# A change to a kernel

A Trainium2 kernel in Tile for eight cores. Each change is traced through the code before it is run; then its result is given, and at the end why.

## The inputs

From the reference program:

~~~python
kernel_name = 'mk_metaformer_d1_conv_nchw256_43d981'
~~~

The reference program's inputs, by name, type and shape, before any split over the cores:

~~~text
x: bfloat16 [4, 256, 64, 64]
L0_conv_w_off0: bfloat16 [27, 256, 3, 3]
L0_conv_b_off0: bfloat16 [27]
L0_conv_w0: bfloat16 [256, 256, 3, 3]
L0_conv_b0: bfloat16 [256]
L0_conv_w_off1: bfloat16 [27, 256, 3, 3]
L0_conv_b_off1: bfloat16 [27]
L0_conv_w1: bfloat16 [256, 256, 3, 3]
L0_conv_b1: bfloat16 [256]
L0_conv_w_off2: bfloat16 [27, 256, 3, 3]
L0_conv_b_off2: bfloat16 [27]
L0_conv_w2: bfloat16 [256, 256, 3, 3]
L0_conv_b2: bfloat16 [256]
L0_ffn_gate_w: bfloat16 [256, 8]
L0_ffn_gate_b: bfloat16 [8]
L0_ffn_W1: bfloat16 [8, 256, 512]
L0_ffn_b1: bfloat16 [8, 512]
L0_ffn_W2: bfloat16 [8, 512, 256]
L0_ffn_b2: bfloat16 [8, 256]
~~~

## The kernel

This version passes the check below. Parts that the changes do not touch are left out, as marked.

~~~python
import numpy as np
import ml_dtypes
import concourse.bass as bass
import concourse.tile as tile
from concourse import mybir
from concourse.kernels import custom_comms
from concourse.kernels.custom_comms.mesh import tile_mesh_allgather_device
BF = mybir.dt.bfloat16
F32 = mybir.dt.float32
I32 = mybir.dt.int32
ACT = mybir.ActivationFunctionType
ALU = mybir.AluOpType
AX = mybir.AxisListType
TOK = 2048
CH = 512
ST = 256
NS = 8
ORDER = (0, 7, 1, 6, 2, 5, 3, 4)
LA = 3
CAP = 64
LAG = 4
PAIRS = [[0, 1], [2, 3], [4, 5], [6, 7]]
def input_shard_spec():
    return {"x": (("core_a", "core_b"), None, None, None)}
def geom(layer):
    if layer == 0:
        rows, cols, halo, pitch = 12, 10, 4, 66
        ws, step = [8] + [4] * 13 + [6], 4
    else:
        rows, cols, halo, pitch = 6, 10, 2, 66
        ws, step = [10] + [8] * 7, 8
    blocks, x0 = [], -1
    for i, w in enumerate(ws):
        blocks.append((x0, w, i * step))
        x0 += w
    return rows, cols, halo, pitch, step, blocks
REACH = (3 * 63 / 64, 63 / 64, 63 / 64)
ROW_B, ROW_P, ROW_C, KROWS = 96, 97, 105, 106
P = 4 * 64 + 4
P2 = 2 * 64 + 4
F2 = 9 * P2
def constants():
    su = np.zeros((KROWS, 2, 3, 128), np.float32)
# ... lines 44 to 49 left out
    for k in range(9):
        g, a = divmod(k, 3)
        for r in range(32):
            col = 32 * a + r
            ch = 2 * k + 1 if r < 16 else 2 * k
            b27[ch, g * 128 + col] = 1
            for j in range(3):
                su[32 * j + ch, :, g, col] = 1
            for v in range(2):
                su[ROW_P + 4 * v + (a if r < 16 else 3), v, g, col] = 1
            if r < 16:
                su[ROW_C, :, g, col] = -r
                sm[ROW_C, g, col] = 40.0
            else:
                su[ROW_C, :, g, col] = (g - 1) - (r - 16)
                b27[18 + k, 384 + g * 96 + col] = 1
# ... lines 66 to 102 left out
def kernel(tc, ins, outs):
# ... lines 104 to 121 left out
    IW = 67
    GF = [nc.dram_tensor(f"image{i}", [IW * IW, 256], BF) for i in range(3)]
    LF = [nc.dram_tensor(f"rows{i}", [TOK, 256], BF) for i in range(3)]
    AF = [nc.dram_tensor(f"both{i}", [2 * TOK, 256], BF) for i in range(3)]
    HB = [geom(i)[2] * 64 for i in range(3)]
    PT = [geom(i)[3] for i in range(3)]
    HALO = [geom(i)[2] for i in range(3)]
    Lx = [nc.dram_tensor(f"lrow{i}", [(32 + 2 * HALO[i]) * PT[i], 256], BF) for i in range(3)]
    EE = [None] + [nc.dram_tensor(f"edge{i}", [6 * HB[i], 256], BF) for i in (1, 2)]
    SND = [None] + [nc.dram_tensor(f"send{i}", [2 * HB[i], 256], BF) for i in (1, 2)]
    Hd = [nc.dram_tensor(f"hat{j}", [32, 2 * F2], BF) for j in range(4)]
    cw_d = [nc.dram_tensor(f"cwd{c}", [16, CH], BF) for c in range(4)]
    from contextlib import ExitStack
    with tc.sbuf_pool(name="const", bufs=1) as cp, tc.sbuf_pool(name="keep", bufs=1) as kp, \
            tc.psum_pool(name="ps", bufs=1) as pp:
        def pst(shape, dt, tag, bufs):
            return pp.tile(shape, dt, name=tag, tag=tag, bufs=bufs)
# ... lines 139 to 141 left out
        call = cp.tile([128, cbuf.shape[1]], BF, name="call")
        nc.sync.dma_start(out=call[:], in_=c_all[:, :])
        x_c = kp.tile([128, 2, TOK], BF, name="x_c")
        xv = ins["x"].rearrange("b (cc p) h w -> p cc (b h w)", p=128)
        xh = kp.tile([128, 2, 256], BF, name="xh")
        nc.sync.dma_start(out=xh[:], in_=xv[:, :, bass.ds(32 * 64 - half * 256, 256)])
        nc.sync.dma_start(out=x_c[:, :, 0:CH], in_=xv[:, :, bass.ds(half * TOK, CH)])
        woraw0 = cp.tile([27, 2304], BF, name="woraw0")
# ... lines 150 to 152 left out
        side = cp.tile([128, 2], F32, name="side")
        nc.sync.dma_start(out=side[:], in_=c_side[bass.ds(half * 128, 128), :])
        def cst(n):
            a, b, r = coff[n]
            return call[0:r, a:b]
# ... lines 158 to 163 left out
        hi = vp.tile([KROWS, TOK], BF, name="hi")
        mhalf = cp.tile([128, 4], F32, name="mhalf")
        nc.vector.memset(mhalf[:], -0.5)
        zer = cp.tile([128, F2 // 2], BF, name="zer")
# ... lines 168 to 170 left out
        amax = cp.tile([114, 3, ST], BF, name="amax")
        nc.vector.memset(amax[96:114], 0.0)
        hrow = HALO[0] * PT[0]
        l0 = Lx[0][:, :]
        nc.gpsimd.dma_start(out=hi[96:106, :], in_=c_pos[:, :])
        nc.gpsimd.dma_start(out=bass.AP(l0.tensor, l0.offset + 64 * 256, [[66 * 256, 40], [1, 512]]), in_=zer[0:40, 0:512])
        for j in range(4):
            nc.gpsimd.dma_start(out=Hd[j][:, :].rearrange("r (q f) -> (r q) f", q=4), in_=zer[:])
        def late_zeros():
            for i in (1, 2):
                l1 = Lx[i][:, :]
                nc.gpsimd.dma_start(out=bass.AP(l1.tensor, l1.offset + 64 * 256, [[66 * 256, 36], [1, 512]]), in_=zer[0:36, 0:512])
                for b0 in (0, 5):
                    nc.gpsimd.dma_start(out=EE[i][b0 * HB[i]:(b0 + 1) * HB[i], :], in_=zer[:, 0:256])
        WT, WO, SU, SM, BB = {}, {}, {}, {}, {}
        OFFW = {}
        def fetch_off_weights(i):
            if i == 0 and not OFFW:
                woraw = woraw0
            else:
                woraw = vp.tile([27, 2304], BF, name="woraw", tag="woraw")
                nc.sync.dma_start(out=woraw[:], in_=ins[f"L0_conv_w_off{i}"].rearrange("o c a b -> o (c a b)"))
            bo = vp.tile([27, 1], BF, name="bo", tag="bo", bufs=2)
            nc.sync.dma_start(out=bo[:], in_=ins[f"L0_conv_b_off{i}"].rearrange("(o u) -> o u", u=1))
            bb = vp.tile([128, 2], F32, name="bb", tag="bb", bufs=2)
            nc.gpsimd.dma_start(out=bb[:], in_=ins[f"L0_conv_b{i}"].rearrange("(oc p) -> p oc", p=128))
            OFFW[i] = woraw, bo, bb
        def load_off_weights(i):
            woraw, bo, bb = OFFW[i]
            wo = vp.tile([128, 2, 9, 32], BF, name="wo", tag="wo", bufs=2)
            nc.vector.memset(wo[:], 0.0)
            wv = woraw[:].rearrange("o (c k) -> o k c", k=9)
            for cc in range(2):
                ps = pst([128, 9, 32], BF, "tp", 2)
                for k in range(9):
                    nc.tensor.transpose(ps[:, k, 0:27], wv[:, k, cc * 128:(cc + 1) * 128], ident[0:27, 0:27])
                nc.vector.tensor_copy(wo[:, cc, :, 0:27], ps[:, :, 0:27])
                yield
            v = 0 if i == 0 else 1
            su = vp.tile([KROWS, 3 * 128], BF, name="su", tag="su", bufs=2)
            sm = vp.tile([KROWS, 3 * 96], BF, name="sm", tag="sm", bufs=2)
            nc.vector.tensor_copy(su[:], cst("su")[:, v * 384:(v + 1) * 384])
            nc.vector.tensor_copy(sm[:], cst("sm"))
            for dst, a, n in ((su, 0, 384), (sm, 384, 288)):
                pb = pst([1, 384], F32, "tp", 2)
                nc.tensor.matmul(pb[:, 0:n], bo[:], cst("b27")[:, a:a + n], start=True, stop=True)
                nc.vector.tensor_copy(dst[96:97, :], pb[:, 0:n])
                yield
            WO[i], SU[i], SM[i], BB[i] = wo, su, sm, bb
        WRAW = {}
        def fetch_conv_weights(i):
            WRAW[i] = wp_.tile([128, 2, 2304], BF, name="wraw", tag="wraw")
            nc.sync.dma_start(out=WRAW[i][:], in_=ins[f"L0_conv_w{i}"].rearrange("(oc p) c a b -> p oc (c a b)", p=128))
        def load_conv_weights(i):
            wraw = WRAW[i]
            wt = wp_.tile([128, 2, 9, 256], BF, name="wt", tag="wt", bufs=2)
            WT[i] = wt
            for cc in range(2):
                for k0 in range(0, 9, 3):
                    ps = pst([128, 3, 256], BF, "tp", 2)
                    for k in range(3):
                        for oc in range(2):
                            wv = wraw[:, oc, :].rearrange("o (c k) -> o k c", k=9)
                            nc.tensor.transpose(ps[:, k, oc * 128:(oc + 1) * 128], wv[:, k0 + k, cc * 128:(cc + 1) * 128], ident)
                    if cc == 0:
                        nc.vector.tensor_copy(wt[:, cc, k0:k0 + 3, :], ps[:])
                    else:
                        nc.scalar.copy(wt[:, cc, k0:k0 + 3, :], ps[:])
                    yield
        def ln_tok(pool, src, ntile, eps, tokbuf, tag="tp", bufs=2):
            mv = pool.tile([128, ntile, 2], F32, name="ln_mv", tag="ln_mv", bufs=3)
            rs = pool.tile([128, ntile], F32, name="ln_rs", tag="ln_rs", bufs=3)
            nm = pool.tile([128, ntile], F32, name="ln_nm", tag="ln_nm", bufs=3)
            ps = pst([128, ntile, 256], BF, tag, bufs)
            for t in range(ntile):
                for cc in range(2):
                    nc.tensor.transpose(ps[:, t, cc * 128:(cc + 1) * 128], src(cc, t), ident)
            yield
            st = pool.tile([128, ntile, 6], F32, name="ln_st", tag="ln_st", bufs=2)
            for t in range(ntile):
                nc.vector.bn_stats(st[:, t, :], ps[:, t, :])
            for t in range(ntile):
                nc.vector.bn_aggr(mv[:, t, :], st[:, t, :])
            nc.vector.tensor_scalar(rs[:], mv[:, :, 1], eps, None, ALU.add)
            nc.gpsimd.tensor_tensor(rs[:], rs[:], mhalf[:, 0:ntile], ALU.pow)
            yield
            nc.vector.scalar_tensor_tensor(nm[:], mv[:, :, 0], -1.0, rs[:], ALU.mult, ALU.mult)
            for t in range(ntile):
                nc.scalar.activation(tokbuf[:, t, :], ps[:, t, :], ACT.Identity, bias=nm[:, t:t + 1], scale=rs[:, t:t + 1])
        FC = {}
        FC[0] = wp_.tile([128, 2, 34, 64], BF, name="fc", tag="fc", bufs=2)
        tokh = vp.tile([128, 2, 256], BF, name="tokh")
        def put_rows(i, row, n, tile_, eng):
            for t in range(n):
                dst = Lx[i][:, :]
                eng.dma_start(out=bass.AP(dst.tensor, dst.offset + (row + 2 * t) * PT[i] * 256, [[PT[i] * 256, 2], [256, 64], [1, 256]]), in_=tile_[:, t, :])
        tokT = vp.tile([128, 2, 256], BF, name="tokT")
        tokB = vp.tile([128, 2, 256], BF, name="tokB")
        def norm_halo():
            yield from ln_tok(vp, lambda cc, t: xh[:, cc, t * 128:(t + 1) * 128], 2, 1e-6, tokh, "s", 4)
            nc.vector.tensor_scalar(tokT[:], tokh[:], side[:, 0:1], None, ALU.mult)
            nc.vector.tensor_scalar(tokB[:], tokh[:], side[:, 1:2], None, ALU.mult)
            put_rows(0, 0, 2, tokT, nc.sync)
            put_rows(0, 36, 2, tokB, nc.sync)
        def norm_strip(s_):
            tok = vp.tile([128, 2, 256], BF, name="tok", tag="tok", bufs=4)
            yield from ln_tok(vp, lambda cc, t: x_c[:, cc, s_ * ST + t * 128:s_ * ST + (t + 1) * 128], 2, 1e-6, tok, "s", 4)
            put_rows(0, 4 + 4 * s_, 2, tok, nc.sync)
            yield
            ps = pst([128, 2, 256], BF, "tp", 2)
            for t in range(2):
                for cc in range(2):
                    nc.tensor.transpose(ps[:, cc, t * 128:(t + 1) * 128], tok[:, t, cc * 128:(cc + 1) * 128], ident)
            nc.vector.tensor_copy(FC[0][:, :, 1 + 4 * s_:5 + 4 * s_, :], ps[:].rearrange("p cc (y x) -> p cc y x", x=64))
        HAL = {}
        def fetch_edges(i):
            hb = HB[i]
            hal = vp.tile([128, 256], BF, name="hal", tag="hal")
            nc.sync.dma_start(out=hal[0:64, :], in_=EE[i][bass.ds(half * (2 * hb) + hb - 64, 64), :])
            nc.sync.dma_start(out=hal[64:128, :], in_=EE[i][bass.ds(half * (2 * hb) + 3 * hb, 64), :])
            dst = Lx[i][:, :]
            for row, src in ((0, half * (2 * hb)), (34, half * (2 * hb) + 3 * hb)):
                nc.sync.dma_start(out=bass.AP(dst.tensor, dst.offset + row * PT[i] * 256, [[PT[i] * 256, 2], [1, 64 * 256]]),
                                  in_=EE[i][bass.ds(src, hb), :].rearrange("(y x) c -> y (x c)", x=64))
            HAL[i] = hal
        def edges(i):
            ps = pst([128, 2, 256], BF, "tp", 2)
            if i == 0:
                top, bot = ps[:, :, 64:128], ps[:, :, 128:192]
                for cc in range(2):
                    nc.tensor.transpose(ps[:, cc, 0:128], tokT[:, 1, cc * 128:(cc + 1) * 128], ident)
                    nc.tensor.transpose(ps[:, cc, 128:256], tokB[:, 0, cc * 128:(cc + 1) * 128], ident)
            else:
                top, bot = ps[:, :, 0:64], ps[:, :, 64:128]
                for cc in range(2):
                    nc.tensor.transpose(ps[:, cc, 0:128], HAL[i][:, cc * 128:(cc + 1) * 128], ident)
            nc.vector.tensor_copy(FC[i][:, :, 0, :], top)
            nc.vector.tensor_copy(FC[i][:, :, 33, :], bot)
        SS, WN, SAMP = {}, {}, {}
        cnt = [0]
        EX = {}
        def stage_a(i, s_):
            rows, cols, halo, pitch, step, blocks = geom(i)
            nb, wp = len(blocks), rows * cols
            fc, wo = FC[i], WO[i]
            sl = slice(s_ * ST, (s_ + 1) * ST)
            pso = pst([128, ST], F32, "b", 1)
            for kx in (1, 0, 2):
                dx = kx - 1
                xa, xb = max(0, -dx), 64 - max(0, dx)
                for cc in range(2):
                    for ky in range(3):
                        pv = pso[32 * ky:32 * ky + 32, :].rearrange("p (y x) -> p y x", x=64)
                        nc.tensor.matmul(pv[:, :, xa:xb], wo[:, cc, 3 * ky + kx, :],
                                         fc[:, cc, 4 * s_ + ky:4 * s_ + ky + 4, xa + dx:xb + dx],
                                         start=(kx == 1 and cc == 0), stop=(kx == 2 and cc == 1), skip_group_check=True)
            nc.scalar.copy(hi[0:96, sl], pso[0:96, :])
            yield
            yield
            H = vp.tile([96, 3, ST], BF, name="H", tag="H", bufs=3)
            a = vp.tile([114, 3, ST], BF, name="ha", tag="ha", bufs=2)
            m = vp.tile([96, 3, ST], BF, name="hm", tag="hm", bufs=2)
            hs_ = hi[:, sl]
            pu = pst([128, 2, ST], F32, "b", 1)
            for g in range(2):
                nc.tensor.matmul(pu[0:96, g, :], SU[i][:, g * 128:g * 128 + 96], hs_, start=True, stop=True)
            nc.scalar.activation(a[0:96, 0:2, :], pu[0:96], ACT.Abs)
            yield
            p2 = pst([128, 2, ST], F32, "b", 1)
            nc.tensor.matmul(p2[0:114, 0, :], SU[i][:, 256:370], hs_, start=True, stop=True)
            nc.tensor.matmul(p2[0:96, 1, :], SM[i][:, 192:288], hs_, start=True, stop=True)
            nc.scalar.activation(a[0:114, 2, :], p2[0:114, 0, :], ACT.Abs)
            nc.scalar.activation(m[:, 2, :], p2[0:96, 1, :], ACT.Sigmoid)
            yield
            pm = pst([128, 2, ST], F32, "b", 1)
            for g in range(2):
                nc.tensor.matmul(pm[0:96, g, :], SM[i][:, g * 96:(g + 1) * 96], hs_, start=True, stop=True)
            nc.scalar.activation(m[:, 0:2, :], pm[0:96], ACT.Sigmoid)
            nc.vector.tensor_scalar(H[:], a[0:96], 1.0, 0.0, ALU.subtract, ALU.min)
            yield
            nc.vector.tensor_tensor(H[:], H[:], m[:], ALU.mult)
            hd = Hd[cnt[0] % 4][:, :]
            cnt[0] += 1
            F = 9 * P
            def hap(off, ap):
                return bass.AP(hd.tensor, hd.offset + off, ap)
            for g in range(3):
                if i == 0:
                    nc.sync.dma_start(out=hap(3 * g * P, [[P + 1, 3], [F, 32], [1, ST]]), in_=H[:, g, :])
                else:
                    for h in range(2):
                        nc.sync.dma_start(out=hap(h * F2 + 3 * g * P2, [[P2 + 1, 3], [2 * F2, 32], [1, 128]]), in_=H[:, g, h * 128:(h + 1) * 128])
            nc.vector.tensor_tensor(amax[96:114, i, :], amax[96:114, i, :], a[96:114, 2, :], ALU.max)
            yield
            if i == 0:
                Ex = vp.tile([128, F], BF, name="Ex", tag="Ex", bufs=3)
                nc.sync.dma_start(out=Ex[0:wp, :], in_=hap(0, [[0, rows], [F, cols], [1, F]]))
                S = vp.tile([128, F], BF, name="S", tag="S", bufs=4)
                nc.sync.dma_start(out=S[0:wp, :], in_=hap(16 * F, [[F, rows], [0, cols], [1, F]]))
            else:
                Ex = vp.tile([128, F2], BF, name="Ex", tag="Ex", bufs=3)
                S = vp.tile([128, F2], BF, name="S", tag="S", bufs=4)
                for h in range(2):
                    nc.sync.dma_start(out=Ex[64 * h:64 * h + wp, :], in_=hap(h * F2, [[0, rows], [2 * F2, cols], [1, F2]]))
                    nc.sync.dma_start(out=S[64 * h:64 * h + wp, :], in_=hap((32 + 5 * h) * F2, [[2 * F2, rows], [0, cols], [1, F2]]))
                    for t in (Ex, S):
                        nc.sync.dma_start(out=t[64 * h + wp:64 * h + 64, :], in_=hap(0, [[2 * F2, 64 - wp], [1, F2]]))
            SS[i, s_], EX[i, s_] = S, Ex
        def windows(i, s_):
            rows, cols, halo, pitch, step, blocks = geom(i)
            nb, wp = len(blocks), rows * cols
            w = vp.tile([128, nb, 256], BF, name="win", tag="win", bufs=3)
            src = Lx[i][:, :]
            base = src.offset + 4 * s_ * pitch * 256
            for h in range(1 if i == 0 else 2):
                for r in range(rows):
                    a = 64 * h + cols * r
                    eng = nc.gpsimd if h == 0 else nc.sync
                    eng.dma_start(out=w[a:a + cols, :, :],
                                        in_=bass.AP(src.tensor, base + (2 * h + r) * pitch * 256, [[256, cols], [256 * step, nb], [1, 256]]))
            WN[i, s_] = w
        def stage_m(i, s_):
            rows, cols = geom(i)[0:2]
            wp, S = rows * cols, SS[i, s_]
            n = P if i == 0 else P2
            if i > 0:
                wp = 128
            for q in range(3):
                qs = slice(3 * n * q, 3 * n * (q + 1))
                nc.vector.tensor_tensor(S[0:wp, qs], EX[i, s_][0:wp, qs], S[0:wp, qs], ALU.mult)
                yield
        def stage_s(i, s_):
            rows, cols, halo, pitch, step, blocks = geom(i)
            wp = rows * cols
            samp = vp.tile([128, 2, 9, 264], BF, name="samp", tag="samp", bufs=2)
            SAMP[i, s_] = samp
            w, S = WN[i, s_], SS[i, s_]
            groups = []
            for bi, b in enumerate(blocks):
                if not groups or sum(x[1] for _, x in groups[-1]) + b[1] > 14:
                    groups.append([])
                groups[-1].append((bi, b))
            Sv = S[0:wp].rearrange("p (k t) -> p k t", k=9)
            for gr in groups:
                xs, nt = gr[0][1][0], sum(x[1] for _, x in gr)
                for cc in range(2):
                    ps = pst([128, CH], F32, "s", 4)
                    pv = ps[:, 0:36 * nt].rearrange("p (k y x) -> p k y x", y=4, x=nt)
                    for bi, (x0, nx, wx0) in gr:
                        rhs = Sv[:, :, x0 + 1:x0 + 2]
                        rhs = bass.AP(rhs.tensor, rhs.offset, [list(rhs.ap[0]), [P, 9], [64, 4], [1, nx]])
                        nc.tensor.matmul(pv[:, :, :, x0 - xs:x0 - xs + nx], w[0:wp, bi, cc * 128:(cc + 1) * 128], rhs, start=True, stop=True)
                    dst = samp[:, cc, :, :].rearrange("p k (y x) -> p k y x", x=66)[:, :, :, xs + 1:xs + 1 + nt]
                    if cc == 0:
                        nc.scalar.copy(dst, pv)
                    else:
                        nc.vector.tensor_copy(dst, pv)
                    yield
        def stage_s2(i, s_):
            rows, cols, halo, pitch, step, blocks = geom(i)
            wp = rows * cols
            samp = vp.tile([128, 2, 9, 264], BF, name="samp", tag="samp", bufs=2)
            SAMP[i, s_] = samp
            w, S = WN[i, s_], SS[i, s_]
            for lo, hi_ in ((0, 3), (3, 6), (6, 8)):
                xs, nt = blocks[lo][0], sum(b[1] for b in blocks[lo:hi_])
                pv = [[pst([128, CH], F32, "s", 4)[:, 0:18 * nt].rearrange("p (k y x) -> p k y x", y=2, x=nt) for h in range(2)] for cc in range(2)]
                for cc in range(2):
                    for bi in range(lo, hi_):
                        x0, nx, wx0 = blocks[bi]
                        for h in range(2):
                            rhs = S[64 * h:64 * h + wp, x0 + 1:x0 + 2]
                            rhs = bass.AP(rhs.tensor, rhs.offset, [list(rhs.ap[0]), [P2, 9], [64, 2], [1, nx]])
                            nc.tensor.matmul(pv[cc][h][:, :, :, x0 - xs:x0 - xs + nx], w[64 * h:64 * h + wp, bi, cc * 128:(cc + 1) * 128], rhs, start=True, stop=True)
                for cc in range(2):
                    for h in range(2):
                        dst = samp[:, cc, :, :].rearrange("p k (y x) -> p k y x", x=66)[:, :, 2 * h:2 * h + 2, xs + 1:xs + 1 + nt]
                        if h == 0:
                            nc.scalar.copy(dst, pv[cc][h])
                        else:
                            nc.vector.tensor_copy(dst, pv[cc][h])
                        yield
        def stage_c(i, s_):
            samp, wt, bb = SAMP[i, s_], WT[i], BB[i]
            sl = slice(s_ * ST, (s_ + 1) * ST)
            if i < 2 and s_ == ORDER[0]:
                FC[i + 1] = wp_.tile([128, 2, 34, 64], BF, name="fc", tag="fc", bufs=2)
            ps = pst([128, 2, ST], F32, "c", 1)
            for oc in range(2):
                n = 0
                for k in range(9):
                    for cc in range(2):
                        nc.tensor.matmul(ps[:, oc, :], wt[:, cc, k, oc * 128:(oc + 1) * 128], samp[:, cc, k, :].rearrange("p (y x) -> p y x", x=66)[:, :, k % 3:k % 3 + 64], start=(n == 0), stop=(n == 17))
                        n += 1
                        yield
            for oc in range(2):
                if i < 2:
                    nc.scalar.activation(FC[i + 1][:, oc, 1 + 4 * s_:5 + 4 * s_, :], ps[:, oc, :].rearrange("p (y x) -> p y x", x=64), ACT.Relu, bias=bb[:, oc:oc + 1])
                else:
                    rl = vp.tile([128, ST], BF, name="rl", tag="rl", bufs=2)
                    nc.scalar.activation(rl[:], ps[:, oc, :], ACT.Relu, bias=bb[:, oc:oc + 1])
                    nc.gpsimd.tensor_tensor(x_c[:, oc, sl], rl[:], x_c[:, oc, sl], ALU.add)
        def stage_t(i, s_):
            if i == 2:
                return
            tok = vp.tile([128, 2, 256], BF, name="tok", tag="tok", bufs=4)
            ps = pst([128, 2, 256], BF, "tp", 2)
            for t in range(2):
                y = 1 + 4 * s_ + 2 * t
                for cc in range(2):
                    nc.tensor.transpose(ps[:, t, cc * 128:(cc + 1) * 128], FC[i + 1][:, cc, y:y + 2, :].rearrange("p y x -> p (y x)"), ident)
            nc.vector.tensor_copy(tok[:], ps[:])
            if s_ == 0:
                nc.gpsimd.dma_start(out=SND[i + 1][0:128, :], in_=tok[:, 0, :])
            if s_ == 7:
                nc.gpsimd.dma_start(out=SND[i + 1][128:256, :], in_=tok[:, 1, :])
                custom_comms.collective(tc, "AllGather", ALU.bypass, PAIRS, ins=[SND[i + 1][:, :]],
                                        outs=[EE[i + 1][HB[i + 1]:5 * HB[i + 1], :]])
            put_rows(i + 1, 2 + 4 * s_, 2, tok, nc.gpsimd)
        def pull(gen, k):
            for _ in range(k):
                next(gen, None)
        def drain(gen):
            for _ in gen:
                pass
        gw = gp.tile([128, 2, 8], BF, name="gw")
        gb = gp.tile([1, 8], BF, name="gb")
        ones1 = gp.tile([1, 128], BF, name="ones1")
        b1 = gp.tile([128, 8, 4], F32, name="b1")
        b1r = gp.tile([32, 128], BF, name="b1r")
        b2 = gp.tile([8, 256], BF, name="b2")
        def fetch_gate():
            nc.sync.dma_start(out=gw[:], in_=ins["L0_ffn_gate_w"].rearrange("(dc p) e -> p dc e", p=128))
            nc.sync.dma_start(out=gb[:], in_=ins["L0_ffn_gate_b"].rearrange("(u e) -> u e", u=1))
            nc.sync.dma_start(out=b1r[:], in_=ins["L0_ffn_b1"].rearrange("e (hc p) -> (e hc) p", p=128))
            nc.sync.dma_start(out=b2[:], in_=ins["L0_ffn_b2"][:, :])
        def gate_consts():
            nc.vector.memset(ones1[:], 1.0)
            psb = pst([128, 32], BF, "tp", 2)
            nc.tensor.transpose(psb[:], b1r[:], ident[0:32, 0:32])
            nc.vector.tensor_copy(b1[:].rearrange("p e h -> p (e h)"), psb[:])
        W1, W2 = {}, {}
        def put_expert(e, flat):
            W1[e] = flat[:, 0:1024].rearrange("p (dc h) -> p dc h", dc=2)
            W2[e] = flat[:, 1024:2048].rearrange("p (hc d) -> p hc d", hc=4)
            nc.sync.dma_start(out=W1[e], in_=ins["L0_ffn_W1"][e, :, :].rearrange("(dc p) h -> p dc h", p=128))
            nc.sync.dma_start(out=W2[e], in_=ins["L0_ffn_W2"][e, :, :].rearrange("(hc p) d -> p hc d", p=128))
        XN, CWT, CWB, FTOK, POS = {}, {}, {}, {}, {}
        omax = gp.tile([128, 4], F32, name="omax")
        def base(c, t):
            return (c if t < 2 else 7 - c) * ST + (t % 2) * 128
        def gate(c):
            tok = gp.tile([128, 4, 256], BF, name="ftok", tag="ftok", bufs=4)
            ln = ln_tok(gp, lambda cc, t: x_c[:, cc, base(c, t):base(c, t) + 128], 4, 1e-5, tok)
            pull(ln, 1)
            yield
            pull(ln, 1)
            yield
            yield
            yield
            drain(ln)
            yield
            yield
            xn = gp.tile([128, 2, CH], BF, name="xn", tag="xn", bufs=2)
            for q in range(2):
                ps = pst([128, 2, 256], BF, "tp", 2)
                for t in range(2):
                    for cc in range(2):
                        nc.tensor.transpose(ps[:, cc, t * 128:(t + 1) * 128], tok[:, 2 * q + t, cc * 128:(cc + 1) * 128], ident)
                nc.vector.tensor_copy(xn[:, :, q * 256:(q + 1) * 256], ps[:])
                yield
            psl = pst([128, 4, 8], F32, "tp", 2)
            for t in range(4):
                for cc in range(2):
                    nc.tensor.matmul(psl[:, t, :], xn[:, cc, t * 128:(t + 1) * 128], gw[:, cc, :], start=(cc == 0), stop=False)
                nc.tensor.matmul(psl[:, t, :], ones1[:], gb[:], start=False, stop=True)
            yield
            lg = gp.tile([128, 4, 8], F32, name="lg", tag="lg", bufs=2)
            nc.vector.tensor_copy(lg[:], psl[:])
            mx = gp.tile([128, 4], F32, name="mx", tag="mx", bufs=2)
            nc.vector.reduce_max(mx[:], lg[:], axis=AX.X)
            ex = gp.tile([128, 4, 8], F32, name="exl", tag="exl", bufs=2)
            nc.vector.tensor_tensor(ex[:], lg[:], mx[:].unsqueeze(2).to_broadcast((128, 4, 8)), ALU.subtract)
            yield
            sg = gp.tile([128, 4, 8], F32, name="sg", tag="sg", bufs=2)
            nc.scalar.activation(sg[:], ex[:], ACT.Sigmoid)
            yield
            nc.vector.tensor_scalar(ex[:], sg[:], -1.0, 1.0, ALU.mult, ALU.add)
            nc.vector.reciprocal(ex[:], ex[:])
            nc.vector.tensor_tensor(ex[:], sg[:], ex[:], ALU.mult)
            sm_ = gp.tile([128, 4], F32, name="sme", tag="sme", bufs=2)
            nc.vector.reduce_sum(sm_[:], ex[:], axis=AX.X)
            nc.vector.reciprocal(sm_[:], sm_[:])
            nc.vector.tensor_tensor(ex[:], ex[:], sm_[:].unsqueeze(2).to_broadcast((128, 4, 8)), ALU.mult)
            gt = gp.tile([128, 4, 8, 8], F32, name="gt", tag="gt", bufs=2)
            eq = gp.tile([128, 4, 8, 8], F32, name="eq", tag="eq", bufs=2)
            B4 = (128, 4, 8, 8)
            pf = ex[:].unsqueeze(2).to_broadcast(B4)
            pe = ex[:].unsqueeze(3).to_broadcast(B4)
            nc.vector.tensor_tensor(gt[:], pf, pe, ALU.is_gt)
            nc.vector.tensor_tensor(eq[:], pf, pe, ALU.is_equal)
            nc.vector.tensor_tensor(eq[:], eq[:], tri.rearrange("p (e f) -> p e f", f=8).unsqueeze(1).to_broadcast(B4), ALU.mult)
            nc.vector.tensor_add(gt[:], gt[:], eq[:])
            yield
            rk = gp.tile([128, 4, 8], F32, name="rk", tag="rk", bufs=2)
            nc.vector.reduce_sum(rk[:], gt[:], axis=AX.X)
            nc.vector.tensor_scalar(rk[:], rk[:], 1.5, None, ALU.is_lt)
            cwp = gp.tile([128, 4, 16], BF, name="cwp", tag="cwp", bufs=4)
            selb = gp.tile([128, 4, 8], BF, name="selb", tag="selb", bufs=2)
            nc.vector.tensor_tensor(cwp[:, :, 0:8], ex[:], rk[:], ALU.mult)
            nc.vector.tensor_copy(selb[:], rk[:])
            yield
            yield
            psp = pst([128, 4, 8], F32, "tp", 2)
            for t in range(4):
                nc.tensor.matmul(psp[:, t, :], cst("before"), selb[:, t, :], start=True, stop=True)
            pos1 = gp.tile([128, 4, 8], F32, name="pos1", tag="pos1", bufs=2)
            nc.vector.scalar_tensor_tensor(pos1[:], psp[:], 1.0, rk[:], ALU.add, ALU.mult)
            nc.vector.tensor_copy(cwp[:, :, 8:16], pos1[:])
            nc.vector.reduce_max(omax[:, c:c + 1], pos1[:].rearrange("p t e -> p (t e)"), axis=AX.X)
            yield
            yield
            cwT = gp.tile([16, CH], BF, name="cwT", tag="cwT", bufs=4)
            ps = pst([16, 512], BF, "tp", 2)
            for t in range(4):
                nc.tensor.transpose(ps[:, t * 128:(t + 1) * 128], cwp[:, t, :], ident)
            nc.vector.tensor_copy(cwT[:], ps[:])
            nc.sync.dma_start(out=cw_d[c][:, :], in_=cwT[:])
            FTOK[c], POS[c] = tok, cwp
            XN[c], CWT[c] = xn, cwT
        items = [(i, s_) for i in range(3) for s_ in ORDER]
        from itertools import chain
# ... lines 603 to 605 left out
        LNS = {s_: norm_strip(s_) for s_ in ORDER}
# ... lines 607 to 635 left out
        for _ in range(6):
# ... lines 637 to 645 left out
        def pause(k):
            for _ in range(k):
                yield
        def edges_gen(i):
            edges(i)
            yield
            yield
        extra = iter(())
        for n in range(len(items) + 1):
            q = n % 8
            i = n // 8
            sgen = (stage_s if n < 8 else stage_s2)(*items[n]) if n < len(items) else iter(())
            cgen = stage_c(*items[n - 1]) if n > 0 else iter(())
            agen = iter(())
            if n + LA < len(items):
# ... lines 661 to 663 left out
            if i < 2:
# ... lines 665 to 667 left out
                if q == 1:
                    extra = chain(extra, load_off_weights(i + 1), load_conv_weights(i + 1))
            mgen = stage_m(*items[n + 1]) if n + 1 < len(items) else iter(())
            for k, _ in enumerate(sgen):
                if k == 1 and n >= 2:
                    stage_t(*items[n - 2])
                pull(cgen, 4 if k else 0)
                pull(agen, 1)
                pull(extra, 1)
# ... lines 677 to 688 left out
            if n in (14, 15):
                if n == 14:
                    w01 = wp_.tile([128, 2, 2304], BF, name="wraw", tag="wraw")
                put_expert(n - 14, w01[:, n - 14, :])
            if n in (17, 18):
                if n == 17:
                    w23 = wp_.tile([128, 2, 9, 256], BF, name="wt", tag="wt", bufs=2)
                    w45 = wp_.tile([128, 2, 34, 64], BF, name="fc", tag="fc", bufs=2)
                    w67 = wp_.tile([128, 2, 2048], BF, name="w67")
# ... lines 698 to 706 left out
        far = kp.tile([114, 1], BF, name="far")
        fmax = kp.tile([114, 3], F32, name="fmax")
        onesq = kp.tile([114, 128], BF, name="onesq")
        fsum = kp.tile([128, 16], BF, name="fsum")
        fall = kp.tile([128, 8, 16], BF, name="fall")
        ftot = kp.tile([128, 2], F32, name="ftot")
        fint = kp.tile([128, 1], I32, name="fint")
        ovf = kp.tile([128, 1], BF, name="ovf")
        fmx = kp.tile([128, 1], F32, name="fmx")
        nc.vector.memset(fsum[:], 0.0)
        def flags():
# ... lines 718 to 732 left out
            nc.vector.tensor_scalar(ftot[:], ftot[:], 1.0, None, ALU.min)
            nc.vector.scalar_tensor_tensor(fint[:], ftot[:, 0:1], 2.0, ftot[:, 1:2], ALU.mult, ALU.add)
        def send(fp, ot, c, strips, t0, N):
            every = fp.tile([128, 8, 2 * N], BF, name="every", tag=f"every{N}", bufs=2)
            tile_mesh_allgather_device(tc, every[:], ot[:].rearrange("p d t -> p (d t)"), "R p f -> S p R f", replica_groups=[list(range(8))])
            for b in range(4):
                for hf in range(2):
                    for j, s_ in strips:
                        y0, a = 32 * hf + 4 * s_, j * ST - t0
                        nc.sync.dma_start(out=out[b, :, y0:y0 + 4, :].rearrange("(dc p) h w -> p dc (h w)", p=128),
                                          in_=every[:, 2 * b + hf, :].rearrange("p (dc t) -> p dc t", dc=2)[:, :, a:a + ST])
        def ffn_sparse(fp):
            iotap = fp.tile([128, 1], F32, name="iotap")
            nc.vector.tensor_copy(iotap[:], cst("iotap"))
            CWP = {}
            def spread(c):
                cwb = fp.tile([128, 2, 4, CH], BF, name="cwpb", tag="cwpb", bufs=2)
                src = cw_d[c][:, :]
                for h in range(2):
                    for k in range(2):
                        nc.sync.dma_start(out=cwb[h * CAP:(h + 1) * CAP, k], in_=bass.AP(src.tensor, src.offset + (8 * k + h) * CH, [[0, CAP], [2 * CH, 4], [1, CH]]))
                CWP[c] = cwb
            def unit(acc, c, u, j):
                D = fp.tile([128, 2, 2, CAP], BF, name="D", tag="D", bufs=3)
# ... lines 757 to 759 left out
                DT = fp.tile([128, 256], BF, name="DT", tag="DT", bufs=7)
                ts_ = slice(u * 256, (u + 1) * 256)
                nc.vector.scalar_tensor_tensor(DT[:], CWP[c][:, 1, j, ts_], iotap[:], CWP[c][:, 0, j, ts_], ALU.is_equal, ALU.mult)
                yield
                px = pst([128, 2, 2, 2, CAP], F32, "tp", 2)
# ... lines 765 to 767 left out
                xg = fp.tile([128, 2, 2, 2 * CAP], BF, name="xg", tag="xg", bufs=3)
                nc.vector.tensor_copy(xg[:], px[:].rearrange("p c e t k -> p c e (t k)"))
                yield
                hs = fp.tile([128, 2, 4, 2 * CAP], BF, name="hsp", tag="hsp", bufs=3)
# ... lines 772 to 781 left out
                yg = fp.tile([128, 2, 256], BF, name="yg", tag="yg", bufs=4)
# ... lines 783 to 785 left out
                for i, t in ((0, 0), (0, 1), (1, 0), (1, 1)):
                    put = nc.scalar.copy if (i, t) == (0, 0) else nc.vector.tensor_copy
                    put(yg[i * CAP:(i + 1) * CAP, t, :], py[t * CAP:(t + 1) * CAP, i, :])
                yield
# ... lines 790 to 794 left out
            def open_acc(c, t0, t1):
                acc = [pst([128, CH], F32, t, 1) for t in ("b", "c")]
                for dc in range(2):
                    nc.tensor.matmul(acc[dc][:, t0:t1], b2[:, dc * 128:(dc + 1) * 128], CWT[c][0:8, t0:t1], start=True, stop=False, skip_group_check=True)
                return acc
            def close_acc(acc, c, t0, t1):
                N = t1 - t0
                ot = fp.tile([128, 2, N], BF, name="ot", tag=f"ot{N}", bufs=2)
                strips = [(j, s_) for j, s_ in enumerate((c, 7 - c)) if t0 <= j * ST < t1]
                for dc in range(2):
                    for j, s_ in strips:
                        a = j * ST - t0
                        nc.vector.tensor_add(ot[:, dc, a:a + ST], x_c[:, dc, s_ * ST:(s_ + 1) * ST], acc[dc][:, j * ST:(j + 1) * ST])
                send(fp, ot, c, strips, t0, N)
            jobs = []
            for c in range(4):
                for (t0, t1) in ([(0, CH)] if c < 3 else [(0, ST), (ST, CH)]):
                    for j in range(4):
                        for u in range(t0 // 256, t1 // 256):
# ... lines 814 to 843 left out
        def unit_gen(acc, c, t0, t1, u, j, unit, open_acc):
            holder = [None, None]
            g = unit(holder, c, u, j)
            for k in range(LAG + 1):
                if k == LAG:
                    if acc[c, t0] is None:
                        acc[c, t0] = open_acc(c, t0, t1)
                    holder[:] = acc[c, t0]
                next(g, None)
                yield
        def ffn(fp, todo):
            def spread(c):
                cwb = fp.tile([128, 8, CH], BF, name="cwb", tag="cwb", bufs=2)
                src = cw_d[c][:, :]
                nc.sync.dma_start(out=cwb[:], in_=bass.AP(src.tensor, src.offset, [[0, 128], [1, 8 * CH]]))
                CWB[c] = cwb
            def experts(c, t0, t1):
                N = t1 - t0
# ... lines 862 to 865 left out
                for e in range(8):
                    hs = fp.tile([128, 4, CH], BF, name="hs", tag="hs", bufs=3)
                    for hc in range(4):
# ... lines 869 to 871 left out
                        nc.scalar.activation(hs[:, hc, 0:N], ps[:, 0:N], ACT.Gelu, bias=b1[:, e, hc:hc + 1])
                        nc.vector.tensor_tensor(hs[:, hc, 0:N], hs[:, hc, 0:N], cwb[:, e, t0:t1], ALU.mult)
                    for dc in range(2):
                        for hc in range(4):
                            nc.tensor.matmul(acc[dc][:, 0:N], W2[e][:, hc, dc * 128:(dc + 1) * 128], hs[:, hc, 0:N],
                                             start=False, stop=(e == 7 and hc == 3))
                ot = fp.tile([128, 2, N], BF, name="ot", tag=f"ot{N}", bufs=2)
# ... lines 879 to 892 left out
            for c in range(4):
                if c >= 2:
                    spread(c)
                if c < 3:
                    experts(c, 0, CH)
                else:
                    experts(c, 0, ST)
                    experts(c, ST, CH)
        def general():
            hi2 = sp.tile([97, ST], BF, name="hi2")
            lo2 = sp.tile([97, ST], BF, name="lo2")
            nc.vector.memset(hi2[96:97, :], 1.0)
            nc.vector.memset(lo2[96:97, :], 0.0)
            xs = sp.tile([128, 2, TOK], BF, name="xs")
            nc.sync.dma_start(out=xs[:], in_=xv[:, :, bass.ds(half * TOK, TOK)])
            grd = sp.tile([128, 16, 18], F32, name="grd")
# ... lines 909 to 916 left out
            for t in range(16):
                tok = sp.tile([128, 1, 256], BF, name="tok", tag="tok", bufs=3)
                drain(ln_tok(sp, lambda cc, _: xs[:, cc, t * 128:(t + 1) * 128], 1, 1e-6, tok))
                nc.sync.dma_start(out=LF[0][t * 128:(t + 1) * 128, :], in_=tok[:, 0, :])
            for i in range(3):
# ... lines 922 to 925 left out
                sel = sp.tile([97, 27], BF, name="sel", tag="sel", bufs=2)
# ... lines 927 to 932 left out
                fc = sp.tile([128, 2, 34, 64], BF, name="fcg", tag="fcg")
                for j in range(17):
                    rows2 = sp.tile([128, 256], BF, name="rows2", tag="rows2", bufs=3)
# ... lines 936 to 956 left out
        def gather_tile(i, t, hi_, lo_, sel, xs, grd):
# ... lines 958 to 960 left out
            om = sp.tile([128, 27], F32, name="om", tag="om", bufs=2)
            nc.vector.tensor_copy(om[:], pom[:])
            nc.scalar.activation(om[:, 18:27], om[:, 18:27], ACT.Sigmoid)
            pos = sp.tile([128, 18], F32, name="pos", tag="pos", bufs=2)
            nc.vector.tensor_tensor(pos[:], om[:, 0:18], grd[:, t, :], ALU.add)
            nc.vector.tensor_scalar(pos[:], pos[:], 0.0, 65.0, ALU.max, ALU.min)
            pi = sp.tile([128, 18], I32, name="pi", tag="pi", bufs=2)
            pf = sp.tile([128, 18], F32, name="pf", tag="pf", bufs=2)
            up = sp.tile([128, 18], F32, name="up", tag="up", bufs=2)
# ... lines 970 to 973 left out
            fr = sp.tile([128, 2, 18], F32, name="fr", tag="fr", bufs=2)
            nc.vector.tensor_tensor(fr[:, 1, :], pos[:], pf[:], ALU.subtract)
            nc.vector.tensor_scalar(fr[:, 0, :], fr[:, 1, :], -1.0, 1.0, ALU.mult, ALU.add)
            fv, pv = fr[:].rearrange("p c (k a) -> p c k a", a=2), pf[:].rearrange("p (k a) -> p k a", a=2)
            fi = sp.tile([128, 9], F32, name="fi", tag="fi", bufs=2)
            nc.vector.scalar_tensor_tensor(fi[:], pv[:, :, 0], float(IW), pv[:, :, 1], ALU.mult, ALU.add)
            ix = sp.tile([128, 4, 9], I32, name="ix", tag="ix", bufs=2)
            wq = sp.tile([128, 4, 9], F32, name="wq", tag="wq", bufs=2)
            for q in range(4):
                a, b = divmod(q, 2)
                nc.vector.tensor_scalar(ix[:, q, :], fi[:], float(a * IW + b), None, ALU.add)
                nc.vector.tensor_tensor(wq[:, q, :], fv[:, a, :, 0], fv[:, b, :, 1], ALU.mult)
                nc.vector.tensor_tensor(wq[:, q, :], wq[:, q, :], om[:, 18:27], ALU.mult)
            smp = sp.tile([128, 2, 9, 128], BF, name="smp", tag="smp", bufs=2)
            for k in range(9):
                acc = sp.tile([128, 256], F32, name="accg", tag="accg", bufs=2)
                bfv = sp.tile([128, 256], BF, name="bfv", tag="bfv", bufs=2)
                for q in range(4):
                    px = sp.tile([128, 256], BF, name="px", tag="px", bufs=4)
                    nc.gpsimd.indirect_dma_start(out=px[:], out_offset=None, in_=GF[i][:, :],
                                                 in_offset=bass.IndirectOffsetOnAxis(ap=ix[:, q, k:k + 1], axis=0))
                    if q == 0:
                        nc.vector.tensor_scalar(acc[:], px[:], wq[:, q, k:k + 1], None, ALU.mult)
                    else:
                        nc.vector.scalar_tensor_tensor(bfv[:] if q == 3 else acc[:], px[:], wq[:, q, k:k + 1], acc[:], ALU.mult, ALU.add)
                ps = pst([128, 2, 128], BF, "tp", 2)
                for cc in range(2):
# ... lines 1001 to 1003 left out
            rl = sp.tile([128, 2, 128], BF, name="rl", tag="rl", bufs=2)
# ... lines 1005 to 1017 left out
            tok = sp.tile([128, 1, 256], BF, name="tok", tag="tok", bufs=3)
# ... lines 1019 to 1031 left out
~~~

## The check

Each version is built for the chip and then run in the instruction-level simulator with its race detector on. The run must end, and the outputs must be finite and agree with the reference within bounds. A version can fail by a data race, a semaphore race, a deadlock, NaN or inf, wrong values, a read of memory that it has not written, or a refusal by the build. The simulator fills memory that was never written with NaN and refuses most reads of bytes that still belong to an earlier tile. Tile gives a tile its slot at its first write; tiles of one tag take their slots in the order in which the code first writes them, while other ready work may be reordered; a deadlock over slots is found when the kernel is built.

## Change 1, to the kernel above

~~~diff
--- before.py
+++ after.py
@@ -336,12 +336,16 @@
                 nc.tensor.matmul(pu[0:96, g, :], SU[i][:, g * 128:g * 128 + 96], hs_, start=True, stop=True)
             nc.scalar.activation(a[0:96, 0:2, :], pu[0:96], ACT.Abs)
             yield
+            if i > 0:
+                yield
             p2 = pst([128, 2, ST], F32, "b", 1)
             nc.tensor.matmul(p2[0:114, 0, :], SU[i][:, 256:370], hs_, start=True, stop=True)
             nc.tensor.matmul(p2[0:96, 1, :], SM[i][:, 192:288], hs_, start=True, stop=True)
             nc.scalar.activation(a[0:114, 2, :], p2[0:114, 0, :], ACT.Abs)
             nc.scalar.activation(m[:, 2, :], p2[0:96, 1, :], ACT.Sigmoid)
             yield
+            if i > 0:
+                yield
             pm = pst([128, 2, ST], F32, "b", 1)
             for g in range(2):
                 nc.tensor.matmul(pm[0:96, g, :], SM[i][:, g * 96:(g + 1) * 96], hs_, start=True, stop=True)
@@ -373,8 +377,6 @@
                 for h in range(2):
                     nc.sync.dma_start(out=Ex[64 * h:64 * h + wp, :], in_=hap(h * F2, [[0, rows], [2 * F2, cols], [1, F2]]))
                     nc.sync.dma_start(out=S[64 * h:64 * h + wp, :], in_=hap((32 + 5 * h) * F2, [[2 * F2, rows], [0, cols], [1, F2]]))
-                    for t in (Ex, S):
-                        nc.sync.dma_start(out=t[64 * h + wp:64 * h + 64, :], in_=hap(0, [[2 * F2, 64 - wp], [1, F2]]))
             SS[i, s_], EX[i, s_] = S, Ex
         def windows(i, s_):
             rows, cols, halo, pitch, step, blocks = geom(i)
@@ -385,7 +387,7 @@
             for h in range(1 if i == 0 else 2):
                 for r in range(rows):
                     a = 64 * h + cols * r
-                    eng = nc.gpsimd if h == 0 else nc.sync
+                    eng = nc.gpsimd if i == 0 or 6 * h + r < 9 else nc.sync
                     eng.dma_start(out=w[a:a + cols, :, :],
                                         in_=bass.AP(src.tensor, base + (2 * h + r) * pitch * 256, [[256, cols], [256 * step, nb], [1, 256]]))
             WN[i, s_] = w
@@ -449,7 +451,8 @@
                             nc.scalar.copy(dst, pv[cc][h])
                         else:
                             nc.vector.tensor_copy(dst, pv[cc][h])
-                        yield
+                for _ in range(4):
+                    yield
         def stage_c(i, s_):
             samp, wt, bb = SAMP[i, s_], WT[i], BB[i]
             sl = slice(s_ * ST, (s_ + 1) * ST)
~~~

### Trace

1. The diff, hunk by hunk.
 - `stage_a`: one more `yield` after the `pu` Abs and one more after the `p2` Sigmoid, for `i > 0`. This touches when the PSUM tag "b" (bufs 1) tiles are written.
 - `stage_a` tail: the loop `for t in (Ex, S)` with its two DMAs per `h` is removed. It touches tags "Ex" (bufs 3) and "S" (bufs 4), partitions 64h+wp to 64h+64.
 - `windows`: the queue choice becomes `i == 0 or 6 * h + r < 9`. It touches tag "win" and the reads of `Lx[i]`.
 - `stage_s2`: the `yield` after each evacuation is replaced by four yields after all four. It touches tag "s" (bufs 4) and `samp`.

2. Yields in `stage_a`. Before, six: two after the `hi` copy, then one each after Abs, the `p2` part, the `H` subtract and the `amax` update. Now eight for layers 1 and 2, so nine pulls finish it. Does a consumer loop supply nine? Layer 0's `ws` is 8, thirteen 4s and 6; groups of at most 14 give 8+4, four of 4+4+4, and 6, so six groups times two `cc` is 12 yields. `stage_s2` gives three times four, also 12. `pull(agen, 1)` runs once per yield, so `stage_a` completes within its item. The construction of `agen` is in omitted lines. Three "b" tiles after `pso` remain in the same code order, each read by ScalarE only, before the next one's first write.

3. `stage_s2` yields. Group (0,3) still allocates four "s" tiles, writes them all, and evacuates all four, `h == 0` on ScalarE and `h == 1` on VectorE. The next group's four tiles take the slots as those copies finish; Tile orders that. The number of yields stays 12, so the pulls of `cgen` (4 for each k above 0, 44 in all, against 36) still suffice. Does `stage_t(*items[n - 2])` at k == 1 change its inputs? It reads `FC[i + 1]` of an item whose `stage_c` ran earlier. Closed.

4. `windows` queues. For layer 1, h=0 rows 0..5 have 6h+r = 0..5, gpsimd; h=1 rows 0..2 have 6..8, gpsimd; rows 3..5 have 9..11, sync. For layer 0, h=0 only and all gpsimd, as before. Does the move lose the order after `put_rows(i + 1, ...)` or `fetch_edges`? Those accesses go through `Lx[i]` and Tile's dependency tracking, not through queue position. The Trainium skill's DMA page states that two DMAs on one queue are not ordered, so neither the old nor the new queue supplied the order; the generated semaphore does. Destinations a = 64h+10r, 10 partitions each, are the same. Closed.

5. The removed fills. In layers 1 and 2, `geom` gives rows 6, cols 10, so `wp` = 60. The remaining DMAs write `Ex[64 * h:64 * h + wp, :]` and the same for `S`: partitions 0..59 and 64..123. The removed ones wrote 60..63 and 124..127. Does anything read those eight partitions?

6. `stage_m` contains `if i > 0: wp = 128`, unchanged. Its instruction is `nc.vector.tensor_tensor(S[0:wp, qs], EX[i, s_][0:wp, qs], S[0:wp, qs], ALU.mult)`, so with n = 132 the first q reads columns 0..395 of partitions 0..127 of both tiles, the last q columns 792..1187. Partitions 60..63 and 124..127 are inside that range for both operands.

7. Could the product's uselessness save it? `stage_s2` takes `S[64 * h:64 * h + wp, ...]` with wp = 60, so the eight rows never reach a matmul and would not alter the outputs. The read itself remains.

8. What lies in those rows? Item 8, (1, 0), takes a new tile of each tag. Layer 0 wrote `Ex[0:wp]` with 120 rows and 2340 columns in earlier tiles of the same tags, so rows 60..63 of a reused slot hold an earlier tile's bytes, and rows 120..127 were never written by layer 0. No printed line between `vp.tile(...)` and `stage_m` writes them in the new tile; the tile objects are created inside `stage_a`, so no earlier memset under those names exists. The first such multiply is issued at n = 7, through `mgen = stage_m(*items[n + 1])`. Middle (1, 6) and last (2, 4) trips have the same hole.

9. Ranking. The yields and the queue split close. The eight unwritten partitions are read on every schedule, at the first layer-1 product, before any value could be compared. The refused read comes ahead of NaN or wrong values. The forecast is that the run should stop there with a read of bytes the current tile has not written.

Verdict before the run: it reads memory that it has not written, or goes out of bounds (chance of passing: 4 in 100).

### Result

The version read memory that it had not written, or went out of bounds.

~~~text
concourse.bass_interp.WorkerFailure: Worker process crashed during simulation: 1 (exit code 1), 2 (exit code 1), 3 (exit code 1), 4 (exit code 1), 5 (exit code 1), 6 (exit code 1), 7 (exit code 1), 8 (exit code 1)
Worker 1 raised RuntimeError: Attempt to read data for sbuf tensor Ex_1837 (id: 148) accessed memory that's potentially conflicting with
- Ex_1155 (line 370, id: 123)
(The other workers' errors are in this exception's `raised`, and on stderr.)
~~~

## Trying a fix

Step 6 found it. `Ex_1837` is the tile being read; `Ex_1155`, made at line 370, is the earlier tile whose bytes the unwritten rows hold. `stage_m` must multiply only the filled rows of `Ex` and `S`; splitting it there keeps the fill DMAs removed.

~~~diff
--- before.py
+++ after.py
@@ -396,9 +396,8 @@
             wp, S = rows * cols, SS[i, s_]
             n = P if i == 0 else P2
-            if i > 0:
-                wp = 128
             for q in range(3):
                 qs = slice(3 * n * q, 3 * n * (q + 1))
-                nc.vector.tensor_tensor(S[0:wp, qs], EX[i, s_][0:wp, qs], S[0:wp, qs], ALU.mult)
+                for a in ((0,) if i == 0 else (0, 64)):
+                    nc.vector.tensor_tensor(S[a:a + wp, qs], EX[i, s_][a:a + wp, qs], S[a:a + wp, qs], ALU.mult)
                 yield
         def stage_s(i, s_):
~~~

For layers 1 and 2 the products now cover partitions 0..59 and 64..123, exactly what the DMAs write and what `stage_s2` reads. Both operands of each product start in one quadrant, the three yields remain, and no tile is added. The new cost is one more VectorE instruction per third. The remaining risk is a second fault behind the first, from the moved yields or queues against left-out lines; the counts found for them make that unlikely. Chance of passing: 90 in 100.

The patched version passed the check.

The run confirms that the patched version passes in the simulator; it was not run on a chip. The patch cures the fault for the check, since nothing unfilled is read. It keeps the whole change and costs one more VectorE instruction per third in layers 1 and 2. "whose bytes the unwritten rows hold" is too wide: layer 0 wrote 120 rows, so that covers 60..63, not 124..127. The yields and queue split were not tested alone.

## Why change 1 failed

The rule is stated in the check: most reads of bytes that still belong to an earlier tile are refused, and it makes no exception here for a product that is never used. In the passing kernel the DMAs of the loop `for t in (Ex, S)` protected the read over all 128 partitions.

A chip's outputs would not be harmed: the VectorE page of the Trainium skill says the lanes are independent, and `stage_s2` takes only `64 * h:64 * h + wp`.

On a chip. Only the checker objects to this; by the code and the pages no harm to the result on a chip follows (not run).

The trace in hindsight. The forecast was right. Step 6 decided it, by finding `wp = 128` unchanged after step 5 had counted 60 written rows per half. Step 8 foresaw the layer 0 bytes. The patched version alters only `stage_m`, so its passing run agrees, for the simulator, with the closures in steps 2 to 4, without testing any of them alone. Step 2 rested on left-out lines for how `agen` is built, and step 8's n = 7 on left-out lines that pull `mgen`; neither changes the cause.

To carry over. When a change removes the writes that fill a tile's padding partitions, check every later instruction on that tile for a range that still spans them, even if its results there are never used.
